# A change to a kernel

A Trainium2 kernel in raw Bass. Each change is traced through the code before it is run; then its result is given, and at the end why.

## The inputs

The reference program's inputs, by name, type and shape:

~~~text
x: float32 [128, 128, 128]
adj: float32 [128, 128, 128]
L0_gnn_epsilon: float32 []
L0_gnn_W1: float32 [128, 512]
L0_gnn_b1: float32 [512]
L0_gnn_rms_weight: float32 [512]
L0_gnn_W2: float32 [512, 128]
L0_gnn_b2: float32 [128]
L0_ffn_gate_w: float32 [128, 16]
L0_ffn_gate_b: float32 [16]
L0_ffn_w1: float32 [16, 128, 256]
L0_ffn_b1: float32 [16, 256]
L0_ffn_w2: float32 [16, 256, 128]
L0_ffn_b2: float32 [16, 128]
L0_ffn_gamma: float32 [128]
L0_ffn_beta: float32 [128]
~~~

## The kernel

This version passes the check below. Parts that the changes do not touch are left out, as marked.

~~~python
import concourse.bass as bass
from concourse import mybir
from contextlib import ExitStack
P = 128
NB = 128
GB = 4
NG = NB // GB
D = 128
H = 512
HC = H // P
E = 16
TOPK = 2
F = 256
FC = F // P
TOK = NB * P
ROW = D + 4
TILE = 256
TH = TILE // P
CAP = TOK + TILE
RING = 3
RING2 = 6
NT = TOK * TOPK // TILE + E - 1
CAP_T = CAP // TILE
FIRST = 6
CUTS = tuple(range(4, 26, 3))
FULL_AT = 29
SEGS = CUTS + (FULL_AT,)
NS = len(SEGS) + 2
LAG = 2
MIX_FROM = FIRST + TOPK * P * GB * SEGS[0] // TILE + E - 1 + LAG
MIXED = (NT - MIX_FROM) // GB
RINGM = 8
BLANK = 11
PG = 4
ROOM_M = 6
NQ = NS * E
WROW = F + FC * D + FC
LN_EPS = 1e-5
RMS_EPS = 1e-6
def gnn_moe(nc, x, adj_t, eps, w1, b1, rms_w, w2, b2, gate_w, gate_b, w_exp, b2_exp, gamma, beta, out):
    fp32, bf16, i32, u32 = mybir.dt.float32, mybir.dt.bfloat16, mybir.dt.int32, mybir.dt.uint32
    ALU, ACT, AX = mybir.AluOpType, mybir.ActivationFunctionType, mybir.AxisListType
    dispatched = nc.dram_tensor("dispatched", [(E + 1) * CAP, ROW], fp32, kind="Internal").ap()
    results = nc.dram_tensor("results", [NT * TILE, D], fp32, kind="Internal").ap()
    r_row = nc.dram_tensor("r_row", [RING, GB, P], fp32, kind="Internal").ap()
    b2_split = nc.dram_tensor("b2_split", [3, E * D], bf16, kind="Internal").ap()
    ctx = ExitStack()
    with ctx:
        def sb(name, shape, dt=fp32):
            return ctx.enter_context(nc.sbuf_tensor(name, shape, dt))
        def sem(name):
            return ctx.enter_context(nc.semaphore(name))
        def ring_of(name, n):
            return [sem(f"{name}{k}") for k in range(n)]
# ... lines 55 to 57 left out
        ones_b = sb("ones_b", [P, P], bf16)
        before = sb("before", [P, P], bf16)
# ... lines 60 to 101 left out
        rows = sb("rows", [P, RING, GB, TOPK, ROW])
# ... lines 103 to 113 left out
        slots = sb("slots", [P, NG, GB * TOPK])
        place = sb("place", [P, NG, GB * TOPK], i32)
        above_i = sb("above_i", [P, E], i32)
        above = sb("above", [P, E])
        closer = sb("closer", [P, E])
        nearer = sb("nearer", [P, PG * GB * TOPK])
        t_n = sb("t_n", [P, 2, 2, E])
        tot = sb("tot", [P, E])
        hist = sb("hist", [P, NS - 2, GB, E], bf16)
        nt_i = sb("nt_i", [P, 2, NS, E], i32)
        nt_f = sb("nt_f", [P, NS - 1, E])
        upto_t = sb("upto_t", [P, NS + 1, E])
        run = sb("run", [P, 2, NS, E // 2 + E])
        sum_t = sb("sum_t", [P, NS])
        end_t = sb("end_t", [P, NS, E])
        jump = sb("jump", [P, 2, NS, E])
        cap_t = sb("cap_t", [P, NS, E])
        fill = sb("fill", [P, 2 * E])
        iota_ef = sb("iota_ef", [P, E])
        f_m = sb("f_m", [1, 2, FIRST, E])
        f_s = sb("f_s", [1, 2, FIRST])
        f_r = sb("f_r", [1, FIRST])
        first_table = sb("first_table", [1, FIRST, 2], i32)
        need = sb("need", [1, NS - 2], i32)
        run2 = sb("run2", [P, 2, 3 * E])
        pick = sb("pick", [P, 2 * E])
        room = work[:, :, :, :].rearrange("p a b c -> p (a b c)")
        t_m = sb("t_m", [P, 2, 2, NQ])
        t_s = sb("t_s", [P, 2, 2])
        t_r = sb("t_r", [P, 2])
# ... lines 144 to 147 left out
        tin = sb("tin", [P, RING2, TH, ROW])
        wts = sb("wts", [P, RING2, WROW])
        tut = sb("tut", [P, 2, TILE])
        hid = sb("hid", [P, 2, FC, TILE])
        gate = sb("gate", [P, 2, TH])
        tout = sb("tout", [P, RING2, TH, D])
        moe = sb("moe", [P, (RINGM - ROOM_M) * GB * TOPK * D])
        n3 = adj_sb
        blank = moe[:, 0:BLANK * D].rearrange("p (a d) -> p a d", d=D)
        results_by_part = results.rearrange("(p a) d -> p a d", p=P)
        g3 = xn
        o3 = agg[:].rearrange("p k (j d) -> p k j d", d=D)
        bank = [ctx.enter_context(nc.psum_tensor(f"bank{k}", [P, 512], fp32)) for k in range(8)]
        h_ps, agg_ps, out_ps, q_ps, misc_ps = bank[0:4], bank[4], bank[5], bank[6], bank[7]
        tut_ps, hid_ps, exp_ps = bank[0:2], bank[2:4], bank[4:6]
        w1_in = sem("w1_in")
# ... lines 164 to 169 left out
        made2 = sem("made2")
# ... lines 171 to 227 left out
        hist_done = sem("hist_done")
# ... lines 229 to 242 left out
        t_out = sem("t_out")
        t_kept = ring_of("t_kept", RING2)
        need_done = sem("need_done")
        zeroed = sem("zeroed")
# ... lines 247 to 260 left out
        def count(i, n, per=1, each=RING):
            return per * n if i is None else i * (per * each) + per * n
        def has(i, g, n=NG):
            return i is not None or 0 <= g < n
        def pipeline(eng, step, first, lead, turns, last, each=RING):
            for t in range(first, lead):
                step(None, t)
            with eng.Fori(0, turns) as i:
                for k in range(each):
                    step(i, lead + k)
            for t in range(lead + turns * each, last):
                step(None, t)
        P1 = (-7, 7, (NG - 7 - 7) // RING, NG + 3)
        P2 = (-1, 7, (NB - 2) // RING2, NT + 1)
        def moe_of(g):
            k = g % RINGM
            part, k = (room, k) if k < ROOM_M else (moe, k - ROOM_M)
            n = GB * TOPK * D
            return part[:, k * n:(k + 1) * n].rearrange("p (j c d) -> p j c d", j=GB, c=TOPK)
        def tiles_and_groups(eng, tile_step, post_step, tail_step):
            pipeline(eng, tile_step, -1, 7, NG // RING2, MIX_FROM, RING2)
            for t in range(MIX_FROM, NT + 1):
                tile_step(None, t)
                turn, quarter = divmod(t - MIX_FROM, GB)
                if turn < MIXED:
                    post_step(turn, (quarter,))
            for turn in range(MIXED, NG - 1):
                post_step(turn)
            tail_step()
        N_MADE = 6
        N_MADE2 = 14
        def pad_rows(r):
            return dispatched[bass.ds(r, TILE), :].rearrange("(p a) w -> p a w", a=TH)
        block = ctx.enter_context(nc.Block())
        @block.sync
        def _(sp):
            sp.dma_start(w1_sb[:], w1).then_inc(w1_in, 16)
            sp.dma_start(b1_sb[:], b1).then_inc(w1_in, 16)
            def step(i, t):
                g = t + 7
                if has(i, g):
# ... lines 302 to 304 left out
                    b = count(i, g, GB)
                    sp.dma_start(xs[:, bass.ds(b, GB), :], x[:, bass.ds(b, GB), :]).then_inc(x_in[k], 16)
                g = t + 5
                if has(i, g):
                    k = g % RING
                    if g >= RING:
                        sp.wait_ge(agg_done, count(i, g - RING + 1))
                    sp.dma_start(adj_sb[:, k], adj_t[:, bass.ds(count(i, g, GB), GB), :]).then_inc(adj_in[k], 16)
                g = t + 1
                if has(i, g):
# ... lines 315 to 322 left out
                if i is None and t == 0:
                    sp.wait_ge(made2, N_MADE2)
                if has(i, t, NT * TILE // P // BLANK):
                    sp.dma_start(results_by_part[:, bass.ds(count(i, t, BLANK), BLANK), :], blank).then_inc(zeroed, 16)
            pipeline(sp, step, *P1)
            sp.wait_ge(b2_cut, 1)
            sp.dma_start(b2_split.rearrange("k (e d) -> e k d", d=D), b2e_part[:]).then_inc(b2_moved, 16)
            sp.wait_ge(b2_moved, 16)
            sp.dma_start(b2e[:], b2_split).then_inc(b2_in, 16)
            sp.wait_ge(made2, N_MADE2)
            sp.dma_start(pad_rows(E * CAP), pad[:]).then_inc(padded, 16)
            def tile_step(i, t, entries=table):
                n = t + 4
                at = count(i, n, 1, RING2)
                loads, keeps = has(i, n, NT), has(i, n - RING2, NT)
                if loads or keeps:
                    k = n % RING2
                    lo, hi = 0 if loads else 2, 3 if keeps else 2
                    _, got = nc.values_load_multi_w_load_instructions(
                        entries[0:1, bass.ds(at, 1), lo:hi].rearrange("p t q -> p (t q)"),
                        engines=[mybir.EngineType.SP], min_val=0, max_val=E * CAP,
                        skip_runtime_bounds_check_because="the table holds rows of the tile list alone")
                    if keeps:
                        sp.wait_ge(t_out, count(i, n - RING2 + 1, 1, RING2))
                        d = nc.s_assert_within(got[-1], 0, (NT - 1) * TILE,
                                               skip_runtime_bounds_check_because="tiles lie densely there")
                        sp.dma_start(results[bass.ds(d, TILE), :].rearrange("(a p) d -> p a d", p=P), tout[:, k])\
                            .then_inc(t_kept[k], 16)
                    if loads:
                        r = nc.s_assert_within(got[0], 0, E * CAP,
                                                skip_runtime_bounds_check_because="clamped in the tile list")
                        w = nc.s_assert_within(got[1], 0, (E - 1) * P,
                                                skip_runtime_bounds_check_because="clamped in the tile list")
                        sp.dma_start(tin[:, k], dispatched[bass.ds(r, TILE), :].rearrange("(a p) w -> p a w", p=P))\
                            .then_inc(tin_in[k], 16)
                        sp.dma_start(wts[:, k], w_exp[bass.ds(w, P), :]).then_inc(wts_in[k], 16)
            sp.wait_ge(first_done, 1)
            for k in range(RING):
                sp.wait_ge(scattered[k], 16 * GB * TOPK * len(range(k, FULL_AT, RING)))
            for n in range(RING2):
                tile_step(None, n - 4, entries=first_table)
            sp.wait_ge(pad_done, 1)
            _, starts = nc.values_load_multi_w_load_instructions(
                pad_row[0:1, 0:E // 2], engines=[mybir.EngineType.SP], min_val=0, max_val=E * CAP)
            for r in starts:
                sp.dma_start(pad_rows(r), pad[:]).then_inc(padded, 16)
            for n in range(RING2, FIRST):
                tile_step(None, n - 4, entries=first_table)
            sp.wait_ge(padded, 16 * (E + 1))
            sp.wait_ge(zeroed, NT * TILE // P // BLANK * 16)
            sp.wait_ge(table_done, 1)
            sp.wait_ge(kept_done, 1)
            for k in range(RING):
                sp.wait_ge(scattered[k], 16 * GB * TOPK * len(range(k, NG, RING)))
            def store(g):
                if 0 <= g < NG:
                    sp.wait_ge(p_o, g + 1)
                    sp.dma_start(out[:, g * GB:(g + 1) * GB, :], o3[:, g % RING]).then_inc(stored[g % RING], 16)
# ... lines 381 to 390 left out
            for k in range(RING):
                sp.wait_ge(stored[k], 16 * len(range(k, NG, RING)))
        @block.gpsimd
        def _(pool):
            nc.gpsimd.memset(ident[:], 0.0).then_inc(ini, 1)
            nc.gpsimd.memset(ln_eps[:], LN_EPS).then_inc(made, 1)
            nc.gpsimd.memset(ln_eps4[:], 4 * LN_EPS).then_inc(made, 1)
            nc.gpsimd.memset(rms_eps[:], RMS_EPS).then_inc(made, 1)
            nc.gpsimd.memset(ones_f[:], 1.0).then_inc(made, 1)
            pool.wait_ge(ini, 1)
            nc.gpsimd.affine_select(out=ident[:], in_=ident[:], compare_op=ALU.not_equal, fill=1.0, base=0,
                                    pattern=[[-1, P]], channel_multiplier=1).then_inc(made, 1)
            nc.gpsimd.memset(ones_b[:], 1.0).then_inc(made, 1)
            nc.gpsimd.memset(before[:], 1.0).then_inc(ini2, 1)
            nc.gpsimd.memset(rows[:], 0.0).then_inc(ini2, 1)
            nc.gpsimd.memset(pad[:], 0.0).then_inc(ini2, 1)
            nc.gpsimd.memset(carry[:, 0], 0.0).then_inc(made2, 1)
            nc.gpsimd.iota(iota_e[:], pattern=[[1, E]], base=0, channel_multiplier=0).then_inc(made2, 1)
            nc.gpsimd.iota(base_i[:], pattern=[[CAP, E]], base=0, channel_multiplier=0).then_inc(made2, 1)
            nc.gpsimd.iota(above_i[:], pattern=[[CAP, E]], base=CAP, channel_multiplier=0).then_inc(made2, 1)
            nc.gpsimd.memset(moe[:, 0:BLANK * D], 0.0).then_inc(made2, 1)
            nc.gpsimd.iota(iota_ti[:], pattern=[[P, 2]], base=0, channel_multiplier=1).then_inc(made2, 1)
            pool.wait_ge(ini2, 3)
            nc.gpsimd.affine_select(out=before[:], in_=before[:], compare_op=ALU.is_gt, fill=0.0, base=0,
                                    pattern=[[1, P]], channel_multiplier=-1).then_inc(made2, 1)
            for values, full, back in ((cap_t[:], CAP_T, (1 - E) * CAP_T), (jump[:, 1], 1, 1 - E)):
                nc.gpsimd.memset(values[:, :, 0:E - 1], float(full)).then_inc(made2, 1)
                nc.gpsimd.memset(values[:, 0:NS - 1, E - 1:E], float(back)).then_inc(made2, 1)
                nc.gpsimd.memset(values[:, NS - 1:NS, E - 1:E], float(full)).then_inc(made2, 1)
            nc.gpsimd.memset(hot[:], 0.0).then_inc(made2, 1)
            pool.wait_ge(made2, N_MADE2)
            def step(i, t):
                g = t - 3
                if has(i, g):
                    k = g % RING
                    pool.wait_ge(slot_done, count(i, g + 1))
                    pool.wait_ge(tanh_done, count(i, g + 1))
                    pool.nop(nofuse=True)
                    for n in range(GB * TOPK):
                        nc.gpsimd.indirect_dma_start(
                            dispatched, bass.IndirectOffsetOnAxis(slot_i[:, k, n:n + 1], 0),
                            rows[:, k, n // TOPK, n % TOPK, :], None).then_inc(scattered[k], 16)
            pipeline(pool, step, *P1)
            pool.wait_ge(x1_done, NG)
            pool.wait_ge(need_done, 1)
            _, needs = nc.values_load_multi_w_load_instructions(
                need[0:1, :], engines=[mybir.EngineType.Pool], min_val=FIRST, max_val=NT)
            for g in range(NG):
                if g == 0 or g in SEGS[:-1]:
                    pool.wait_ge(t_out, needs[len([c for c in SEGS if c <= g])])
                elif g == SEGS[-1]:
                    for k in range(RING2):
                        pool.wait_ge(t_kept[k], 16 * len(range(k, NT, RING2)))
                if g % PG == 0:
                    pool.wait_ge(place_done, g // PG + 1)
                if g >= RINGM:
                    pool.wait_ge(p_n, g - RINGM + 1)
                pool.nop(nofuse=True)
                for n in range(GB * TOPK):
                    nc.gpsimd.indirect_dma_start(
                        moe_of(g)[:, n // TOPK, n % TOPK, :], None, results,
                        bass.IndirectOffsetOnAxis(place[:, g, n:n + 1], 0)).then_inc(moe_in[g % RINGM], 16)
        @block.tensor
        def _(pe):
# ... lines 455 to 469 left out
            def step(i, t):
                def hidden(c):
                    if t >= 1:
                        pe.wait_ge(z_done, count(i, HC * (t - 1) + c + 1, 1, RING * HC))
                    nc.tensor.matmul(h_ps[c][:, :], w1_sb[:, c * P:(c + 1) * P], agg[:, t % RING],
                                     start=True, stop=True).then_inc(h_done, 1)
                def out_layer(g, graphs):
                    for j in graphs:
                        for c in range(HC):
                            last = nc.tensor.matmul(out_ps[:, j * D:(j + 1) * D],
                                                    work[:, g % RING, c, j * P:(j + 1) * P], w2_sb[:, c, :],
                                                    start=(c == 0), stop=(c == HC - 1))
                    return last
# ... lines 483 to 495 left out
                if has(i, g):
                    k = g % RING
                    if i is None and g == 0:
                        pe.wait_ge(made2, N_MADE2)
                    pe.wait_ge(cnt_done, count(i, g + 1))
                    if g >= 1:
# ... lines 502 to 514 left out
                if has(i, g):
                    k = g % RING
                    pe.wait_ge(rs_done[2], count(i, g + 1))
                    if has(i, g + 1):
                        pe.wait_ge(agg_out, count(i, g + 2))
                    nc.tensor.transpose(agg_ps[0:GB, 0:P], rs[:, 2, k, :], ident[:]).then_inc(rb_done, 1)
                g = t + 2
                if has(i, g):
# ... lines 523 to 564 left out
                if has(i, g):
                    if i is None and g == 0:
                        pe.wait_ge(gw2_made, 1)
                    pe.wait_ge(ut_out, count(i, g + 1))
                    for j in range(GB):
                        last = nc.tensor.matmul(misc_ps[:, j * E:(j + 1) * E], ut[:, j * P:(j + 1) * P],
                                                gw2_sb[:], start=True, stop=True)
                    last.then_inc(lg_done, 1)
                if i is None and t == NG - 1:
                    pe.wait_ge(hist_done, NS - 2)
                    pe.wait_ge(ms_out, NG)
                    for j in range(GB):
                        last = nc.tensor.matmul(q_ps[:, 0:(NS - 2) * E].rearrange("p (s e) -> p s e", e=E), ones_b[:],
                                                hist[:, :, j, :], start=(j == 0), stop=(j == GB - 1))
                    last.then_inc(past_done, 1)
            pipeline(pe, step, *P1)
            pe.wait_ge(carry_done, NG)
            pe.wait_ge(slote_done, NG)
            pe.wait_ge(ms_out, NG)
# ... lines 584 to 594 left out
            nc.tensor.transpose(misc_ps[0:1, 0:P], t_c[:, 2, 0:1], ident[:])
            nc.tensor.transpose(misc_ps[0:1, P:P + E], t_c[0:E, 2, 1:2], ident[0:E, 0:E]).then_inc(rows_done, 1)
            def tile_step(i, t):
                n = t - 1
                if has(i, n, NT):
                    e = pe.value_load(table[0:1, bass.ds(count(i, n, 1, RING2), 1), 1], min_val=0,
                                      max_val=(E - 1) * D)
                n = t + 1
                if has(i, n, NT):
                    k = n % RING2
                    pe.wait_ge(tin_in[k], count(i, n // RING2 + 1, 16, 1))
                    if n >= 2:
                        pe.wait_ge(t_ut, count(i, n - 1, 1, RING2))
                    for a in range(TH):
                        last = nc.tensor.transpose(tut_ps[n % 2][:, a * P:(a + 1) * P], tin[:, k, a, 0:D],
                                                   ident[:])
                    last.then_inc(t_tr, 1)
                n = t
                if has(i, n, NT):
                    k = n % RING2
                    pe.wait_ge(wts_in[k], count(i, n // RING2 + 1, 16, 1))
                    pe.wait_ge(t_ut, count(i, n + 1, 1, RING2))
                    if n >= 2:
                        pe.wait_ge(t_relu, count(i, n - 1, 1, RING2))
                    for c in range(FC):
                        last = nc.tensor.matmul(hid_ps[n % 2][:, c * TILE:(c + 1) * TILE],
                                                wts[:, k, c * P:(c + 1) * P], tut[:, n % 2, :],
                                                start=True, stop=True)
                    last.then_inc(t_h, 1)
                n = t - 1
                if has(i, n, NT):
                    k = n % RING2
                    pe.wait_ge(t_relu, count(i, n + 1, 1, RING2))
                    if n >= 2:
                        pe.wait_ge(t_out, count(i, n - 1, 1, RING2))
                    nc.tensor.matmul(exp_ps[n % 2][:, 0:TH * D].rearrange("p (a d) -> p a d", d=D), ones_b[0:3, :],
                                     b2e[0:3, bass.ds(e, D)].unsqueeze(1).broadcast_to([3, TH, D]),
                                     start=True, stop=False)
                    for a in range(TH):
                        for c in range(FC):
                            last = nc.tensor.matmul(exp_ps[n % 2][:, a * D:(a + 1) * D],
                                                    hid[:, n % 2, c, a * P:(a + 1) * P],
                                                    wts[:, k, F + c * D:F + (c + 1) * D],
                                                    start=False, stop=(a == TH - 1 and c == FC - 1))
                    last.then_inc(t_o, 1)
# ... lines 640 to 644 left out
        def _(act):
# ... lines 646 to 655 left out
            def step(i, t):
# ... lines 657 to 678 left out
                if has(i, g):
                    k = g % RING
                    if i is None and g == 0:
                        act.wait_ge(made2, N_MADE2)
                    if g >= RING:
                        act.wait_ge(scattered[k], count(i, g // RING, 16 * GB * TOPK, 1))
                    act.wait_ge(nb_done[1], count(i, g + 1))
                    act.nop(nofuse=True)
# ... lines 687 to 713 left out
                def half_gap(g):
                    act.wait_ge(gap_done, count(i, g + 1))
                    gap = rows[:, g % RING, :, :, D + 1:D + 2].rearrange("p j c o -> p (j c o)")
                    nc.scalar.activation(gap, gap, ACT.Tanh, scale=0.5).then_inc(tanh_done, 1)
# ... lines 718 to 733 left out
            def tile_step(i, t):
                n = t
                if has(i, n, NT):
                    k = n % RING2
                    if n >= 2:
                        act.wait_ge(t_o, count(i, n - 1, 1, RING2))
                    act.wait_ge(t_h, count(i, n + 1, 1, RING2))
                    for c in range(FC):
                        last = nc.scalar.activation(
                            hid[:, n % 2, c, :], hid_ps[n % 2][:, c * TILE:(c + 1) * TILE], ACT.Relu,
                            bias=wts[:, k, F + FC * D + c:F + FC * D + c + 1], scale=2.0)
                    last.then_inc(t_relu, 1)
# ... lines 746 to 758 left out
            def root(g):
                k = g % RING
                act.wait_ge(p_bn, g + 1)
                nc.scalar.activation(sd[:, 0, k, :], bn[:, 0, k, :, 2], ACT.Sqrt, bias=ln_eps[:, 0:1],
                                     scale=1.0 / D).then_inc(p_sd, 1)
            def post_step(turn, quarters=range(GB)):
                if 1 in quarters:
                    normalise(turn - 1, 0)
                if 2 in quarters:
                    normalise(turn - 1, 1)
                    root(turn)
            def tail_step():
                for g in (NG - 2, NG - 1):
                    if g == NG - 1:
                        root(g)
                    normalise(g, 0)
                    normalise(g, 1)
            tiles_and_groups(act, tile_step, post_step, tail_step)
        @block.vector
        def _(dve):
            n = [0]
            def link(ins):
                n[0] += 1
                ins.then_inc(tab, 1)
                dve.wait_ge(tab, n[0])
            def setup_gram():
                dve.wait_ge(w1_in, 32)
                nc.vector.tensor_tensor(b1_sq[:], b1_sb[:], b1_sb[:], ALU.mult).then_inc(gram_ev, 1)
                dve.wait_ge(gram_ev, 1)
                nc.vector.tensor_reduce(b1_sum[:], b1_sq[:], axis=AX.X, op=ALU.add).then_inc(gram_ev, 1)
                dve.wait_ge(gram_tr, 1)
                nc.vector.tensor_copy(w1t_sb[:].rearrange("p c d -> p (c d)"), h_ps[0][:, :]).then_inc(gram_ev, 1)
# ... lines 791 to 799 left out
            def setup_out():
                dve.wait_ge(mid_in, 16 * 4)
                nc.vector.tensor_scalar(gw2_sb[:], gw_sb[:], 2.0, None, ALU.mult).then_inc(gw2_made, 1)
            def setup_tiles():
                dve.wait_ge(made2, N_MADE2)
                dve.wait_ge(late_in, 16 * 3)
                link(nc.vector.tensor_copy(base_e[:], base_i[:]))
                link(nc.vector.tensor_copy(above[:], above_i[:]))
                link(nc.vector.tensor_copy(iota_t[:], iota_ti[:]))
                link(nc.vector.tensor_copy(iota_ef[:], iota_e[:]))
                link(nc.vector.tensor_copy(b2e_part[:, 0], b2e_sb[:]))
                link(nc.vector.tensor_tensor(b2e_rest[:, 0], b2e_sb[:], b2e_part[:, 0], ALU.subtract))
                link(nc.vector.tensor_copy(b2e_part[:, 1], b2e_rest[:, 0]))
                link(nc.vector.tensor_tensor(b2e_rest[:, 1], b2e_rest[:, 0], b2e_part[:, 1], ALU.subtract))
                nc.vector.tensor_copy(b2e_part[:, 2], b2e_rest[:, 1]).then_inc(b2_cut, 1)
            def tiles_of(totals, s, n, more):
                link(nc.vector.tensor_scalar(nt_i[:, 0, s:s + n, :], totals, float(more), None, ALU.add))
                link(nc.vector.tensor_single_scalar(nt_i[:, 1, s:s + n, :], nt_i[:, 0, s:s + n, :],
                                                    TILE.bit_length() - 1, op=ALU.arith_shift_right))
            def running_sum(s, n):
                for step in range(4):
                    a, b = run[:, step % 2, s:s + n, :], run[:, (step + 1) % 2, s:s + n, :]
                    link(nc.vector.tensor_tensor(b[:, :, E // 2:], a[:, :, E // 2:],
                                                 a[:, :, E // 2 - (1 << step):E // 2 + E - (1 << step)], ALU.add))
            flat = lambda a: a.rearrange("p s e -> p (s e)")
            def segments(s, n):
                link(nc.vector.tensor_tensor(run[:, 0, s:s + n, E // 2:], upto_t[:, s + 1:s + 1 + n, :],
                                             upto_t[:, s:s + n, :], ALU.subtract))
                running_sum(s, n)
                link(nc.vector.tensor_tensor(end_t[:, s:s + n, :], run[:, 0, s:s + n, E // 2:],
                                             sum_t[:, s:s + n].unsqueeze(2).broadcast_to([P, n, E]), ALU.add))
                link(nc.vector.tensor_tensor(flat(jump[:, 0, s:s + n]), flat(upto_t[:])[:, s * E + 1:(s + n) * E + 1],
                                             flat(upto_t[:])[:, (s + 1) * E:(s + n + 1) * E], ALU.subtract))
                link(nc.vector.tensor_tensor(jump[:, 0, s:s + n], jump[:, 0, s:s + n], cap_t[:, s:s + n], ALU.add))
            def first_tiles():
                dve.wait_ge(past_done, 1)
                past = q_ps[:, 0:(NS - 2) * E].rearrange("p (s e) -> p s e", e=E)
                tiles_of(past[:, 0:NS - 2], 0, NS - 2, TILE - 1)
                tiles_of(past[:, NS - 3:NS - 2], NS - 2, 1, 0)
                link(nc.vector.tensor_copy(nt_f[:], nt_i[:, 1, 0:NS - 1, :]))
                full = nt_f[:, NS - 2, :]
                link(nc.vector.tensor_tensor(pick[:, 0:E], full, nt_f[:, 0, :], ALU.min))
                link(nc.vector.tensor_tensor(pick[:, E:], full, pick[:, 0:E], ALU.subtract))
                link(nc.vector.tensor_copy(run2[:, 0, E:], pick[:]))
                for step in range(5):
                    a, b = run2[:, step % 2], run2[:, (step + 1) % 2]
                    link(nc.vector.tensor_tensor(b[:, E:], a[:, E:], a[:, E - (1 << step):3 * E - (1 << step)], ALU.add))
                link(nc.vector.scalar_tensor_tensor(out=fill[:], in0=pick[:], scalar=float(FIRST),
                                                    in1=run2[:, 1, E:], op0=ALU.add, op1=ALU.subtract))
                link(nc.vector.scalar_tensor_tensor(out=fill[:], in0=fill[:], scalar=0.0, in1=pick[:],
                                                    op0=ALU.max, op1=ALU.min))
                link(nc.vector.tensor_tensor(upto_t[:, 1, :], fill[:, 0:E], fill[:, E:], ALU.add))
                link(nc.vector.tensor_tensor(upto_t[:, 2:NS, :], nt_f[:, 0:NS - 2, :],
                                             upto_t[:, 1:2, :].broadcast_to([P, NS - 2, E]), ALU.max))
                link(nc.vector.tensor_reduce(sum_t[:], upto_t[:, 0:NS, :], axis=AX.X, op=ALU.add))
                nc.vector.tensor_scalar(need[:], sum_t[0:1, 2:NS], float(LAG), None, ALU.add).then_inc(need_done, 1)
                segments(0, NS - 1)
                across = lambda a: a.unsqueeze(1).broadcast_to([1, FIRST, E])
                link(nc.vector.tensor_tensor(f_m[:, 0], across(end_t[0:1, 0, :]),
                                             iota_ef[0:1, 0:FIRST].unsqueeze(2).broadcast_to([1, FIRST, E]),
                                             ALU.is_le))
                link(nc.vector.tensor_tensor(f_m[:, 1], f_m[:, 0], across(jump[0:1, 0, 0, :]), ALU.mult))
                link(nc.vector.tensor_reduce(f_s[:], f_m[:], axis=AX.X, op=ALU.add))
                link(nc.vector.tensor_tensor(f_r[:], f_s[:, 1, :], iota_ef[0:1, 0:FIRST], ALU.add))
                link(nc.vector.tensor_scalar(first_table[:, :, 0], f_r[:], float(TILE), None, ALU.mult))
                nc.vector.tensor_scalar(first_table[:, :, 1], f_s[:, 0, :], float(P), None, ALU.mult)\
                    .then_inc(first_done, 1)
            def pair_statistics(ln, k, q, rows_of_two):
                return nc.vector.bn_stats(bn[:, ln, k, 2 * q:2 * q + 2, :].rearrange("p j s -> p (j s)"),
                                          rows_of_two.rearrange("p j d -> p d j"))
            def statistics(ln, i, g):
                for q in range(GB // 2):
                    last = pair_statistics(ln, g % RING, q, xs[:, bass.ds(count(i, g, GB) + 2 * q, 2), :])
                last.then_inc(bn_done[ln], 1)
            def scales(kind, i, g):
                k = g % RING
                dve.wait_ge(sd_done[kind], count(i, g + 1))
                nc.vector.reciprocal(rs[:, kind, k], sd[:, kind, k]).then_inc(rs_done[kind], 1)
            def offset(ln, i, g):
                k = g % RING
                dve.wait_ge(rs_done[ln], count(i, g + 1))
                nc.vector.scalar_tensor_tensor(out=nb[:, ln, k], in0=bn[:, ln, k, :, 1], scalar=-1.0,
                                               in1=rs[:, ln, k], op0=ALU.mult, op1=ALU.mult)\
                    .then_inc(nb_done[ln], 1)
            def step(i, t):
# ... lines 885 to 890 left out
                if i is None and t == 2:
                    nc.vector.memset(run[:], 0.0).then_inc(cleared, 1)
                    nc.vector.memset(upto_t[:, 0, :], 0.0).then_inc(cleared, 1)
                    nc.vector.memset(run2[:], 0.0).then_inc(cleared, 1)
                    dve.wait_ge(cleared, 3)
# ... lines 896 to 945 left out
                if has(i, g):
# ... lines 947 to 956 left out
                    nc.vector.tensor_reduce(slot_f[:], slot_m[:].rearrange("p j c e -> p (j c) e"),
                                            axis=AX.X, op=ALU.add).then_inc(slotf_done, 1)
                    dve.wait_ge(slotf_done, count(i, g + 1))
                    nc.vector.tensor_copy(slot_i[:, k, :], slot_f[:]).then_inc(slot_done, 1)
                    nc.vector.tensor_copy(slots[:, bass.ds(count(i, g), 1), :].rearrange("p o n -> p (o n)"), slot_f[:])\
                        .then_inc(slots_done, 1)
                    if (g + 1 in CUTS or g + 1 == FULL_AT) if i is None else g % RING == 0:
                        cut = NS - 3 if i is None and g + 1 == FULL_AT else count(i, (g - RING) // RING, 1, 1)
                        dve.wait_ge(carry_done, count(i, g + 1))
                        nc.vector.tensor_copy(hist[:, bass.ds(cut, 1)].rearrange("p s j e -> p (s j e)"),
                                              carry[:, (k + 1) % RING].rearrange("p j e -> p (j e)"))\
                            .then_inc(hist_done, 1)
                g = t
                if has(i, g):
                    k = g % RING
                    dve.wait_ge(rb_in[k], count(i, g // RING + 1, 16, 1))
# ... lines 973 to 1005 left out
                if has(i, g):
                    dve.wait_ge(ms_done, count(i, g + 1))
                    nc.vector.tensor_scalar(msv[:, g % RING], q_ps[:, 0:GB], b1_norm[:, 0:1], 0.0,
                                            ALU.add, ALU.max).then_inc(ms_out, 1)
                if i is None and t == NG:
                    first_tiles()
# ... lines 1012 to 1034 left out
            link(nc.vector.tensor_tensor(t_n[:, 1], t_n[:, 0], closer[:].unsqueeze(1).broadcast_to([P, 2, E]), ALU.mult))
            link(nc.vector.tensor_reduce(t_c[:, 2], t_n[:, 1], axis=AX.X, op=ALU.add))
            nc.vector.tensor_tensor(t_c[:, 2], t_c[:, 2], t_r[:], ALU.add).then_inc(back_done, 1)
            dve.wait_ge(rows_done, 1)
            found = q_ps[0:1, 0:2 * (P + E)].rearrange("p (q t) -> p q t", q=2)
            nc.vector.tensor_copy(table[:, 0:NT, 0:2].rearrange("p t q -> p q t"), found[:, :, 0:NT])\
                .then_inc(table_done, 1)
            dve.wait_ge(rows_done, 2)
            nc.vector.tensor_copy(table[:, RING2:, 2], misc_ps[0:1, 0:NT]).then_inc(kept_done, 1)
            dve.wait_ge(u_done, NG)
            dve.wait_ge(slots_done, NG)
            over = prod[:].rearrange("p (n e) -> p n e", e=E)
            of_entries = lambda a: a.unsqueeze(1).broadcast_to([P, PG * GB * TOPK, E])
            def places(i, c):
                groups = bass.ds(count(i, c, PG, 1), PG)
                own = slots[:, groups, :].rearrange("p g n -> p (g n)")
                link_p = count(i, 3 * c, 1, 3)
                nc.vector.tensor_tensor(over, own.unsqueeze(2).broadcast_to([P, PG * GB * TOPK, E]), of_entries(above[:]),
                                        ALU.is_ge).then_inc(over_done, 1)
                dve.wait_ge(over_done, link_p + 1)
                nc.vector.tensor_tensor(over, over, of_entries(closer[:]), ALU.mult).then_inc(over_done, 1)
                dve.wait_ge(over_done, link_p + 2)
                nc.vector.tensor_reduce(nearer[:], over, axis=AX.X, op=ALU.add).then_inc(over_done, 1)
                dve.wait_ge(over_done, link_p + 3)
                nc.vector.tensor_tensor(place[:, groups, :].rearrange("p g n -> p (g n)"), own, nearer[:], ALU.add)\
                    .then_inc(place_done, 1)
            places(None, 0)
            def tile_step(i, t):
                n = t + 1
                if has(i, n, NT):
                    dve.wait_ge(t_tr, count(i, n + 1, 1, RING2))
                    if n >= 2:
                        dve.wait_ge(t_h, count(i, n - 1, 1, RING2))
                    nc.vector.tensor_copy(tut[:, n % 2, :], tut_ps[n % 2][:, 0:TILE]).then_inc(t_ut, 1)
                n = t - 1
                if has(i, n, NT):
                    k = n % RING2
                    nc.vector.tensor_scalar(gate[:, n % 2], tin[:, k, :, D + 1], 0.5, 0.5, ALU.mult, ALU.add)\
                        .then_inc(t_gate, 1)
                b = t - 7
                if has(i, b, NG):
                    xb = xs[:, bass.ds(count(i, b, GB, RING2), GB), :]
                    nc.vector.tensor_tensor(xb, xb, beta_sb[:, :].unsqueeze(1).broadcast_to([P, GB, D]), ALU.add)\
                        .then_inc(beta_in, 1)
                if has(i, n, NT):
                    if n >= LAG:
                        dve.wait_ge(t_kept[(n - LAG) % RING2], count(i, (n - LAG) // RING2 + 1, 16, 1))
                    dve.wait_ge(t_o, count(i, n + 1, 1, RING2))
                    dve.wait_ge(t_gate, count(i, n + 1, 1, RING2))
                    for a in range(TH):
                        last = nc.vector.scalar_tensor_tensor(
                            out=tout[:, k, a, :], in0=exp_ps[n % 2][:, a * D:(a + 1) * D],
                            scalar=gate[:, n % 2, a:a + 1], in1=tin[:, k, a, 0:D], op0=ALU.mult, op1=ALU.add)
                    last.then_inc(t_out, 1)
                if i is None and t in (0, 3):
                    places(None, 1 + t // 3)
                if i is not None and t == 7 + RING2 - 1:
                    places(i, 3)
            def scale(g):
                if 0 <= g < NG:
                    k = g % RING
                    dve.wait_ge(p_sd, g + 1)
                    nc.vector.reciprocal(rs[:, 0, k], sd[:, 0, k, :]).then_inc(p_rs, 1)
                    dve.wait_ge(p_rs, g + 1)
                    nc.vector.scalar_tensor_tensor(out=nb[:, 0, k], in0=bn[:, 0, k, :, 1], scalar=-1.0,
                                                   in1=rs[:, 0, k], op0=ALU.mult, op1=ALU.mult)\
                        .then_inc(p_nb, 1)
            def add_up(g):
                both = moe_of(g)
                dve.wait_ge(moe_in[g % RINGM], 16 * GB * TOPK * (g // RINGM + 1))
                nc.vector.tensor_tensor(both[:, :, 0, :], both[:, :, 0, :], both[:, :, 1, :], ALU.add)\
                    .then_inc(p_sum, 1)
            def moments(g):
                dve.wait_ge(p_sum, g + 1)
                dve.nop(nofuse=True)
                for q in range(GB // 2):
                    last = pair_statistics(0, g % RING, q, moe_of(g)[:, 2 * q:2 * (q + 1), 0, :])
                last.then_inc(p_bn, 1)
            def weigh(g):
                if 0 <= g < NG:
                    k = g % RING
                    dve.wait_ge(p_n, g + 1)
                    nc.vector.tensor_tensor(g3[:, k], n3[:, k],
                                            gamma_sb[:, :].unsqueeze(1).broadcast_to([P, GB, D]), ALU.mult)\
                        .then_inc(p_g, 1)
            def finish(g):
                if 0 <= g < NG:
                    k = g % RING
                    if g >= RING:
                        dve.wait_ge(stored[k], 16 * (g // RING))
                    dve.wait_ge(p_g, g + 1)
                    dve.wait_ge(beta_in, g + 1)
                    nc.vector.tensor_tensor(o3[:, k], g3[:, k], xs[:, g * GB:(g + 1) * GB, :], ALU.add)\
                        .then_inc(p_o, 1)
            def post_step(turn, quarters=range(GB)):
                if 0 in quarters:
                    scale(turn - 1)
                    add_up(turn)
                if 1 in quarters:
                    moments(turn)
                if 2 in quarters:
                    weigh(turn - 2)
                if 3 in quarters:
                    finish(turn - 2)
            def tail_step():
                scale(NG - 2)
                for g in (NG - 3, NG - 2, NG - 1):
                    if g == NG - 1:
                        add_up(g)
                        moments(g)
                        scale(g)
                    weigh(g)
                    finish(g)
            tiles_and_groups(dve, tile_step, post_step, tail_step)
def kernel(**inputs):
# ... lines 1150 to 1158 left out
    ], axis=2).reshape(E * P, WROW)
# ... lines 1160 to 1170 left out
    args = [nc.dram_tensor(f"in_{k}", v.shape, mybir.dt.from_np(v.dtype), kind="ExternalInput").ap()
            for k, v in arrays.items()]
    out = nc.dram_tensor("out_0", (P, NB, D), mybir.dt.float32, kind="ExternalOutput").ap()
# ... lines 1174 to 1177 left out
~~~

## The check

Each version is built for the chip and then run in the instruction-level simulator with its race detector on. The run must end, and the outputs must be finite and agree with the reference within bounds. A version can fail by a data race, a semaphore race, a deadlock, NaN or inf, wrong values, a read of memory that it has not written, or a refusal by the build. The simulator fills memory that was never written with NaN and refuses most reads of bytes that still belong to an earlier tile. The race detector takes semaphore waits and drains, with what follows from them, as order. Queue order serves between TensorE's matmuls and transposes, except in the row-tile case below; on another engine it does not order a compute instruction's write after an earlier compute instruction's read, whatever the distance. It also counts as data races, when nothing orders them, two engines on one PSUM bank and 32-partition quadrant, reads included; two matmuls from different row tiles of one tiling mode into one bank and quadrant; and two Pool instructions in which different Q7 cores both read or both write the same 16 partitions, the cores being counted from each operand's start partition. A wait on an engine's compute instruction covers its earlier compute instructions. Most reads of SBUF or PSUM bytes last written under another tensor's name are refused, padding included.

## Change 1, to the kernel above

~~~diff
--- before.py
+++ after.py
@@ -22,14 +22,13 @@
 NT = TOK * TOPK // TILE + E - 1
 CAP_T = CAP // TILE
 FIRST = 6
-CUTS = tuple(range(4, 26, 3))
 FULL_AT = 29
-SEGS = CUTS + (FULL_AT,)
+SEGS = (3, 4, 7, 8, 11, 15, 19, 23, 27, FULL_AT)
 NS = len(SEGS) + 2
 LAG = 2
-MIX_FROM = FIRST + TOPK * P * GB * SEGS[0] // TILE + E - 1 + LAG
+MIX_FROM = max(FIRST + 4 * min(c for c in SEGS if c > g) + E - 1 + LAG - 4 * g for g in range(FULL_AT))
 MIXED = (NT - MIX_FROM) // GB
-RINGM = 8
+RINGM = 9
 BLANK = 11
 PG = 4
 ROOM_M = 6
@@ -119,7 +118,7 @@
         nearer = sb("nearer", [P, PG * GB * TOPK])
         t_n = sb("t_n", [P, 2, 2, E])
         tot = sb("tot", [P, E])
-        hist = sb("hist", [P, NS - 2, GB, E], bf16)
+        hist = sb("hist", [P, FULL_AT, GB, E], bf16)
         nt_i = sb("nt_i", [P, 2, NS, E], i32)
         nt_f = sb("nt_f", [P, NS - 1, E])
         upto_t = sb("upto_t", [P, NS + 1, E])
@@ -134,7 +133,9 @@
         f_s = sb("f_s", [1, 2, FIRST])
         f_r = sb("f_r", [1, FIRST])
         first_table = sb("first_table", [1, FIRST, 2], i32)
-        need = sb("need", [1, NS - 2], i32)
+        need = sb("need", [1, NS - 1], i32)
+        need_f = sb("need_f", [1, 1])
+        done_w = sb("done_w", [1, LAG])
         run2 = sb("run2", [P, 2, 3 * E])
         pick = sb("pick", [P, 2 * E])
         room = work[:, :, :, :].rearrange("p a b c -> p (a b c)")
@@ -151,9 +152,9 @@
         hid = sb("hid", [P, 2, FC, TILE])
         gate = sb("gate", [P, 2, TH])
         tout = sb("tout", [P, RING2, TH, D])
-        moe = sb("moe", [P, (RINGM - ROOM_M) * GB * TOPK * D])
+        more_room = rows[:].rearrange("p k b c w -> p (k b c w)")
         n3 = adj_sb
-        blank = moe[:, 0:BLANK * D].rearrange("p (a d) -> p a d", d=D)
+        blank = tout[:].rearrange("p k a d -> p (k a) d")[:, 0:BLANK]
         results_by_part = results.rearrange("(p a) d -> p a d", p=P)
         g3 = xn
         o3 = agg[:].rearrange("p k (j d) -> p k j d", d=D)
@@ -274,12 +275,12 @@
         P2 = (-1, 7, (NB - 2) // RING2, NT + 1)
         def moe_of(g):
             k = g % RINGM
-            part, k = (room, k) if k < ROOM_M else (moe, k - ROOM_M)
+            part, k = (room, k) if k < ROOM_M else (more_room, k - ROOM_M)
             n = GB * TOPK * D
             return part[:, k * n:(k + 1) * n].rearrange("p (j c d) -> p j c d", j=GB, c=TOPK)
         def tiles_and_groups(eng, tile_step, post_step, tail_step):
             pipeline(eng, tile_step, -1, 7, NG // RING2, MIX_FROM, RING2)
-            for t in range(MIX_FROM, NT + 1):
+            for t in range(MIX_FROM, NT + 1 + LAG):
                 tile_step(None, t)
                 turn, quarter = divmod(t - MIX_FROM, GB)
                 if turn < MIXED:
@@ -356,6 +357,7 @@
                         sp.dma_start(tin[:, k], dispatched[bass.ds(r, TILE), :].rearrange("(a p) w -> p a w", p=P))\
                             .then_inc(tin_in[k], 16)
                         sp.dma_start(wts[:, k], w_exp[bass.ds(w, P), :]).then_inc(wts_in[k], 16)
+            sp.wait_ge(zeroed, NT * TILE // P // BLANK * 16)
             sp.wait_ge(first_done, 1)
             for k in range(RING):
                 sp.wait_ge(scattered[k], 16 * GB * TOPK * len(range(k, FULL_AT, RING)))
@@ -369,7 +371,6 @@
             for n in range(RING2, FIRST):
                 tile_step(None, n - 4, entries=first_table)
             sp.wait_ge(padded, 16 * (E + 1))
-            sp.wait_ge(zeroed, NT * TILE // P // BLANK * 16)
             sp.wait_ge(table_done, 1)
             sp.wait_ge(kept_done, 1)
             for k in range(RING):
@@ -408,7 +409,7 @@
             nc.gpsimd.iota(iota_e[:], pattern=[[1, E]], base=0, channel_multiplier=0).then_inc(made2, 1)
             nc.gpsimd.iota(base_i[:], pattern=[[CAP, E]], base=0, channel_multiplier=0).then_inc(made2, 1)
             nc.gpsimd.iota(above_i[:], pattern=[[CAP, E]], base=CAP, channel_multiplier=0).then_inc(made2, 1)
-            nc.gpsimd.memset(moe[:, 0:BLANK * D], 0.0).then_inc(made2, 1)
+            nc.gpsimd.memset(tout[:], 0.0).then_inc(made2, 1)
             nc.gpsimd.iota(iota_ti[:], pattern=[[P, 2]], base=0, channel_multiplier=1).then_inc(made2, 1)
             pool.wait_ge(ini2, 3)
             nc.gpsimd.affine_select(out=before[:], in_=before[:], compare_op=ALU.is_gt, fill=0.0, base=0,
@@ -432,15 +433,12 @@
                             rows[:, k, n // TOPK, n % TOPK, :], None).then_inc(scattered[k], 16)
             pipeline(pool, step, *P1)
             pool.wait_ge(x1_done, NG)
-            pool.wait_ge(need_done, 1)
+            pool.wait_ge(need_done, 2)
             _, needs = nc.values_load_multi_w_load_instructions(
-                need[0:1, :], engines=[mybir.EngineType.Pool], min_val=FIRST, max_val=NT)
+                need[0:1, :], engines=[mybir.EngineType.Pool], min_val=FIRST, max_val=NT + LAG)
             for g in range(NG):
-                if g == 0 or g in SEGS[:-1]:
+                if g == 0 or g in SEGS:
                     pool.wait_ge(t_out, needs[len([c for c in SEGS if c <= g])])
-                elif g == SEGS[-1]:
-                    for k in range(RING2):
-                        pool.wait_ge(t_kept[k], 16 * len(range(k, NT, RING2)))
                 if g % PG == 0:
                     pool.wait_ge(place_done, g // PG + 1)
                 if g >= RINGM:
@@ -571,10 +569,10 @@
                                                 gw2_sb[:], start=True, stop=True)
                     last.then_inc(lg_done, 1)
                 if i is None and t == NG - 1:
-                    pe.wait_ge(hist_done, NS - 2)
+                    pe.wait_ge(hist_done, FULL_AT)
                     pe.wait_ge(ms_out, NG)
                     for j in range(GB):
-                        last = nc.tensor.matmul(q_ps[:, 0:(NS - 2) * E].rearrange("p (s e) -> p s e", e=E), ones_b[:],
+                        last = nc.tensor.matmul(q_ps[:, 0:FULL_AT * E].rearrange("p (s e) -> p s e", e=E), ones_b[:],
                                                 hist[:, :, j, :], start=(j == 0), stop=(j == GB - 1))
                     last.then_inc(past_done, 1)
             pipeline(pe, step, *P1)
@@ -833,9 +831,16 @@
                 link(nc.vector.tensor_tensor(jump[:, 0, s:s + n], jump[:, 0, s:s + n], cap_t[:, s:s + n], ALU.add))
             def first_tiles():
                 dve.wait_ge(past_done, 1)
-                past = q_ps[:, 0:(NS - 2) * E].rearrange("p (s e) -> p s e", e=E)
-                tiles_of(past[:, 0:NS - 2], 0, NS - 2, TILE - 1)
-                tiles_of(past[:, NS - 3:NS - 2], NS - 2, 1, 0)
+                past = q_ps[:, 0:FULL_AT * E].rearrange("p (s e) -> p s e", e=E)
+                by_four = q_ps[:, 0:(FULL_AT - 1) * E].rearrange("p (b c e) -> p b c e", c=4, e=E)
+                whole = nt_i[:, 0, 0:4].rearrange("p (b c) e -> p b c e", c=2)
+                link(nc.vector.tensor_scalar(whole, by_four[:, 0:2, 2:4], float(TILE - 1), None, ALU.add))
+                link(nc.vector.tensor_scalar(nt_i[:, 0, 4:9], by_four[:, 2:7, 2], float(TILE - 1), None, ALU.add))
+                link(nc.vector.tensor_scalar(nt_i[:, 0, 9:10], past[:, FULL_AT - 1:FULL_AT], float(TILE - 1), None,
+                                             ALU.add))
+                link(nc.vector.tensor_scalar(nt_i[:, 0, 10:11], past[:, FULL_AT - 1:FULL_AT], 0.0, None, ALU.add))
+                link(nc.vector.tensor_single_scalar(nt_i[:, 1, 0:NS - 1], nt_i[:, 0, 0:NS - 1],
+                                                    TILE.bit_length() - 1, op=ALU.arith_shift_right))
                 link(nc.vector.tensor_copy(nt_f[:], nt_i[:, 1, 0:NS - 1, :]))
                 full = nt_f[:, NS - 2, :]
                 link(nc.vector.tensor_tensor(pick[:, 0:E], full, nt_f[:, 0, :], ALU.min))
@@ -852,7 +857,7 @@
                 link(nc.vector.tensor_tensor(upto_t[:, 2:NS, :], nt_f[:, 0:NS - 2, :],
                                              upto_t[:, 1:2, :].broadcast_to([P, NS - 2, E]), ALU.max))
                 link(nc.vector.tensor_reduce(sum_t[:], upto_t[:, 0:NS, :], axis=AX.X, op=ALU.add))
-                nc.vector.tensor_scalar(need[:], sum_t[0:1, 2:NS], float(LAG), None, ALU.add).then_inc(need_done, 1)
+                nc.vector.tensor_scalar(need[:, 0:NS - 2], sum_t[0:1, 2:NS], float(LAG), None, ALU.add).then_inc(need_done, 1)
                 segments(0, NS - 1)
                 across = lambda a: a.unsqueeze(1).broadcast_to([1, FIRST, E])
                 link(nc.vector.tensor_tensor(f_m[:, 0], across(end_t[0:1, 0, :]),
@@ -960,10 +965,9 @@
                     nc.vector.tensor_copy(slot_i[:, k, :], slot_f[:]).then_inc(slot_done, 1)
                     nc.vector.tensor_copy(slots[:, bass.ds(count(i, g), 1), :].rearrange("p o n -> p (o n)"), slot_f[:])\
                         .then_inc(slots_done, 1)
-                    if (g + 1 in CUTS or g + 1 == FULL_AT) if i is None else g % RING == 0:
-                        cut = NS - 3 if i is None and g + 1 == FULL_AT else count(i, (g - RING) // RING, 1, 1)
+                    if has(i, g, FULL_AT):
                         dve.wait_ge(carry_done, count(i, g + 1))
-                        nc.vector.tensor_copy(hist[:, bass.ds(cut, 1)].rearrange("p s j e -> p (s j e)"),
+                        nc.vector.tensor_copy(hist[:, bass.ds(count(i, g), 1)].rearrange("p s j e -> p (s j e)"),
                                               carry[:, (k + 1) % RING].rearrange("p j e -> p (j e)"))\
                             .then_inc(hist_done, 1)
                 g = t
@@ -1039,6 +1043,8 @@
             found = q_ps[0:1, 0:2 * (P + E)].rearrange("p (q t) -> p q t", q=2)
             nc.vector.tensor_copy(table[:, 0:NT, 0:2].rearrange("p t q -> p q t"), found[:, :, 0:NT])\
                 .then_inc(table_done, 1)
+            link(nc.vector.tensor_reduce(need_f[:], upto_t[0:1, NS, :], axis=AX.X, op=ALU.add))
+            nc.vector.tensor_scalar(need[:, NS - 2:], need_f[:], float(LAG), None, ALU.add).then_inc(need_done, 1)
             dve.wait_ge(rows_done, 2)
             nc.vector.tensor_copy(table[:, RING2:, 2], misc_ps[0:1, 0:NT]).then_inc(kept_done, 1)
             dve.wait_ge(u_done, NG)
@@ -1086,6 +1092,9 @@
                             out=tout[:, k, a, :], in0=exp_ps[n % 2][:, a * D:(a + 1) * D],
                             scalar=gate[:, n % 2, a:a + 1], in1=tin[:, k, a, 0:D], op0=ALU.mult, op1=ALU.add)
                     last.then_inc(t_out, 1)
+                elif i is None and NT <= n < NT + LAG:
+                    dve.wait_ge(t_kept[(n - LAG) % RING2], 16 * ((n - LAG) // RING2 + 1))
+                    nc.vector.memset(done_w[:, n - NT:n - NT + 1], 0.0).then_inc(t_out, 1)
                 if i is None and t in (0, 3):
                     places(None, 1 + t // 3)
                 if i is not None and t == 7 + RING2 - 1:
~~~

### Trace

1. Hunks in order.
- Constants: SEGS becomes ten cuts 3,4,7,8,11,15,19,23,27,29; CUTS goes; NS is 12, NQ 192; MIX_FROM is a maximum; RINGM is 9.
- `hist` grows to 29 slices; `need` has 11 entries; `need_f` and `done_w` are new.
- `moe` is removed; `more_room` views `rows`; `blank` views `tout`.
- `moe_of` uses `more_room`; `tiles_and_groups` runs LAG steps longer.
- SP: the `zeroed` wait moves ahead of the first tile loads.
- Pool: memset of `tout` for `moe`; `need_done` 2; the `t_kept` waits at g=29 become a `t_out` wait.
- PE: `hist_done` 29, and a matmul into 464 columns of `q_ps`.
- DVE: `first_tiles` picks cuts from `q_ps`; `hist` is copied at each g<29; the last need is computed late; two trailing memsets increment `t_out`.

2. Constants. NT = 128+15 = 143, NG = 32. MIX_FROM is 23 + 4·max(next cut − g). The widest gap is 4 (11 to 15, for instance), so 39, and MIXED = 104//4 = 26. Every g below 29 has a later cut, so `min` is never empty.

3. Space. `moe` frees 2·1024·4 = 8192 bytes per partition. `hist` adds 20·64·2 = 2560, and one more NS slice adds about a kilobyte over the small tables. Use falls.

4. Ring shapes. `rows` holds 3·4·2·132 = 3168 floats; three slots of 1024 need 3072. `room` still holds six. `rows` keeps its own name, so the gathers write and DVE reads under one name.

5. Could a gather into `rows` overtake a scatter that still reads `rows`? Slot 6 is first written at g=6, after `pool.wait_ge(t_out, needs[...])` at g=0, 3 and 4. The first need is the tiles of three groups, at least 12, plus 2. `t_out` ≥ 14 means tile 6 was computed. SP loads tile 6 only after `sp.wait_ge(scattered[k], ... range(k, NG, RING))`, then `tin_in` leads to PE, `t_tr` to DVE and `t_out` to Pool. These are full semaphore counts, which is the completion order that the Trainium skill's DMA page demands. The writers of `rows` precede the scatters through `slot_done` and `tanh_done`. Ordered.

6. Reuse with nine slots: g=9 waits `p_n` ≥ 1, g=31 waits 23. The sum and moments of the old group precede its normalisation, so the slot is free. DVE waits `moe_in[g % RINGM]` at 128·(g//9+1), which matches eight gathers of 16 per turn. The creation of that ring is left out.

7. `blank`. `tout` flattens to 12 rows of 128, of which 11 are taken. Pool zeroes all of `tout` with one `made2` increment, as `moe` had, so N_MADE2 = 14 stands. SP waits `made2` before the first blank DMA. Could DVE write tile 0 into `tout` while a blank still reads it? There are 286/11 = 26 blanks, and SP now waits 416 before any tile load; DVE's `tout` write follows `tin_in`. The moved wait closes it, and the write to `results` too.

8. `hist`. In the loop `has` is true; the turns run t 7..24, so the groups copied there stay under 29 as long as their g is at most t + 4 (its offset is left out). Outside, `0 <= g < 29`. All 29 slices are written once, `hist_done` reaches 29, and the last copy is at g=28, the group whose copy (at FULL_AT) also came last before. PE's wait therefore does not need a later DVE step than it did.
Does reading `carry[:, (k + 1) % RING]` at every g race its overwriting three groups later? That entry is also the input carry of g+1, whose slots are formed after this copy on DVE. The carry code is left out; a wait on a DVE compute instruction of that later use covers the earlier copy, since a wait on an engine's compute instruction covers its earlier compute instructions.

9. PSUM. 29·16 = 464 columns, inside the 512 fp32 that one bank holds per the Trainium skill's PSUM page. The first of four matmuls starts the group, and `ms_out` NG precedes it, so the printed reader of `q_ps` has finished. Other `q_ps` users in the left-out PE lines cannot be checked.

10. Cut selection. `by_four[:, 0:2, 2:4]` is slices 2,3,6,7, cuts 3,4,7,8. `by_four[:, 2:7, 2]` is 10,14,18,22,26, cuts 11,15,19,23,27. Slice 28 is cut 29, written rounded up to entry 9 and rounded down to entry 10. The shift covers 0..10 and `full` is `nt_f[:, 10]`. Inputs are fp32 PSUM, one tensor input each, outputs SBUF. Each is linked. `upto_t[:, 2:12]` takes ten entries; correct.

11. Needs. Ten come from `sum_t[0:1, 2:12]`, the eleventh from `upto_t[0:1, NS, :]`. The write of that slice is left out, but `segments` on the last segment reads it and it feeds the table just finished. `need_f` is linked before use. Both `need_done` increments are DVE's, and Pool waits for 2 before loading all eleven. The index at g=27 is 9, at g=29 is 10.

12. Does `t_out` ≥ m+2 prove m tiles kept? Tile n increments after the wait on tile n−2's `t_kept`, so a value of m+2 means n = m+1 passed and tile m−1 is kept. For m = 143 the value 145 is needed: steps t=144 and 145 give n=143 and 144, waiting `t_kept[3]` and `t_kept[4]` at 16·24. Tiles 3..141 and 4..142 by six are 24 each. The bound NT+LAG fits. The two memsets write different words. This replaces the removed `t_kept` waits; unused tiles beyond m lie outside the places gathered, as far as the place formula shows.

13. Could DVE block on a gather that needs a later tile? `add_up(g)` comes after `tile_step(39+4g)`, when `t_out` = 39+4g. The need is at most 4c+15+6+2. g=0: 35 against 39. g=11: 83 against 83. g=23: 131 against 131. g=25: 131 against 139. Groups from 26 on come after all 145 increments. No cycle.

14. Could the trailing waits hang on SP? Turn 25 ends at t=142 with `finish(23)`, so `p_o` is 24 when DVE waits for tiles 141 and 142 to be kept. SP's interleaving of `store` with those keeps is left out. A cycle needs a store of group 24 or later ahead of the last keep; nothing printed shows one. ACT's extra steps do nothing, since n = 144, 145 fail `has`.

15. Weighing: no printed line gives a fault. The riskiest new access is the gather into `rows`, closed by the full `scattered` waits on SP ahead of tile 6 and the `t_out` wait on Pool. What remains is the unseen order of SP's last keeps and stores. The forecast is that the version passes.

Verdict before the run: it passes the check (chance of passing: 79 in 100).

### Result

The version passed the check. It also gave the right result on a Trainium2 chip.

## Why change 1 passed

A near version was refused by the build:

~~~text
AssertionError: ran out of SBUF while allocating tensor moe (dt.float32[128, 2048]); need 8192B, have 5696B (base=223648, top=229344)
  line 1183, in kernel: gnn_moe(nc, *args, out)
  line 155, in gnn_moe: moe = sb("moe", [P, (RINGM - ROOM_M) * GB * TOPK * D])
  line 49, in sb: return ctx.enter_context(nc.sbuf_tensor(name, shape, dt))
~~~

From that version to this one (the hunks that bear on the fault; 2 others are left out):

~~~diff
--- before.py
+++ after.py
@@ -29,5 +29,5 @@
 MIX_FROM = max(FIRST + 4 * min(c for c in SEGS if c > g) + E - 1 + LAG - 4 * g for g in range(FULL_AT))
 MIXED = (NT - MIX_FROM) // GB
-RINGM = 8
+RINGM = 9
 BLANK = 11
 PG = 4
@@ -153,7 +153,7 @@
         gate = sb("gate", [P, 2, TH])
         tout = sb("tout", [P, RING2, TH, D])
-        moe = sb("moe", [P, (RINGM - ROOM_M) * GB * TOPK * D])
+        more_room = rows[:].rearrange("p k b c w -> p (k b c w)")
         n3 = adj_sb
-        blank = moe[:, 0:BLANK * D].rearrange("p (a d) -> p a d", d=D)
+        blank = tout[:].rearrange("p k a d -> p (k a) d")[:, 0:BLANK]
         results_by_part = results.rearrange("(p a) d -> p a d", p=P)
         g3 = xn
@@ -276,5 +276,5 @@
         def moe_of(g):
             k = g % RINGM
-            part, k = (room, k) if k < ROOM_M else (moe, k - ROOM_M)
+            part, k = (room, k) if k < ROOM_M else (more_room, k - ROOM_M)
             n = GB * TOPK * D
             return part[:, k * n:(k + 1) * n].rearrange("p (j c d) -> p j c d", j=GB, c=TOPK)
@@ -358,4 +358,5 @@
                             .then_inc(tin_in[k], 16)
                         sp.dma_start(wts[:, k], w_exp[bass.ds(w, P), :]).then_inc(wts_in[k], 16)
+            sp.wait_ge(zeroed, NT * TILE // P // BLANK * 16)
             sp.wait_ge(first_done, 1)
             for k in range(RING):
@@ -371,5 +372,4 @@
                 tile_step(None, n - 4, entries=first_table)
             sp.wait_ge(padded, 16 * (E + 1))
-            sp.wait_ge(zeroed, NT * TILE // P // BLANK * 16)
             sp.wait_ge(table_done, 1)
             sp.wait_ge(kept_done, 1)
@@ -410,5 +410,5 @@
             nc.gpsimd.iota(base_i[:], pattern=[[CAP, E]], base=0, channel_multiplier=0).then_inc(made2, 1)
             nc.gpsimd.iota(above_i[:], pattern=[[CAP, E]], base=CAP, channel_multiplier=0).then_inc(made2, 1)
-            nc.gpsimd.memset(moe[:, 0:BLANK * D], 0.0).then_inc(made2, 1)
+            nc.gpsimd.memset(tout[:], 0.0).then_inc(made2, 1)
             nc.gpsimd.iota(iota_ti[:], pattern=[[P, 2]], base=0, channel_multiplier=1).then_inc(made2, 1)
             pool.wait_ge(ini2, 3)
~~~

The place most easily broken was space, and then the aliasing that bought it. The build's message decides the first: the near version had 223648 of 229344 bytes taken, 5696 left, and `moe` needed (8 − 6)·1024·4 = 8192, short by 2496. The starting kernel fitted the same 8192 because its `hist` had 9 slices; 29 slices add 2560 bytes, and one more segment about 960 over the printed tables.

The passing version drops that allocation: `more_room` views `rows`, whose 3168 floats hold three slots of 1024. No later SBUF allocation is printed.

The aliases then need order, a rule taken from the code and the DMA page's full-count completion. Slot 6 of the gathers overwrites `rows` only after `pool.wait_ge(t_out, needs[...])`. The first need is at least 14, so tile 6 has been computed, and SP loads that tile only after every `scattered` count. `blank` now views `tout`, and `sp.wait_ge(zeroed, ...)` stands before the first tile load, so no tile is written there, or kept in `results`, while a blank is in flight. `rows` without the `t_out` gate, or the `zeroed` wait left late, is not run.

The trace in hindsight. Step 3 met the limit that stopped the near version: `moe` frees 8192 bytes against about 3.5 KiB added. Steps 5 and 7 decided the safety of the two aliases, by the `scattered` and `t_out` waits and by 26 blanks counted to 416. Recounts of steps 2, 10, 12 and 13 agree: 39, the ten cuts, 145, and 83 against 83 at g=11.

Left-out lines bore on step 6 (the size of `moe_in`), step 8 (the offset of g and the `carry` code), step 9 (other users of `q_ps`), step 11 (the writer of `upto_t` at NS) and step 14 (the order of stores and last keeps). The simulator pass settles these for the checker. The chip run gave the right result.

To carry over. When a buffer is dropped to make room and its users move onto older tensors, add up the freed and added bytes, then find for each alias the full-count wait that ends the old DMA reads before the first new write.
